# A change to a kernel

A Trainium2 kernel in raw Bass. Each change is traced through the code before it is run; then its result is given, and at the end why.

## The inputs

From the reference program:

~~~python
kernel_name = 'mk_decoder_preln_d2_seqx_r4_e046d4'
~~~

The reference program's inputs, by name, type and shape:

~~~text
x: float32 [4, 512, 512]
ctx_1024: float32 [4, 512, 256]
L0_attn_wq: float32 [2048, 512]
L0_attn_wk: float32 [512, 512]
L0_attn_wv: float32 [512, 512]
L0_attn_wo: float32 [512, 2048]
L0_xattn_Wq: float32 [128, 256]
L0_xattn_bq: float32 [128]
L0_xattn_Wk: float32 [128, 256]
L0_xattn_bk: float32 [128]
L0_ffn_lut: float32 [16]
L0_ffn_gate_idx: int32 [1376, 512]
L0_ffn_up_idx: int32 [1376, 512]
L0_ffn_down_idx: int32 [512, 1376]
L1_attn_W_attn: float32 [512, 1536]
L1_attn_W_proj: float32 [512, 512]
L1_attn_lambda_q1: float32 [512]
L1_attn_lambda_k1: float32 [512]
L1_attn_lambda_q2: float32 [512]
L1_attn_lambda_k2: float32 [512]
L1_xattn_in_proj_w: float32 [512, 256]
L1_xattn_conv_w: float32 [512, 4]
L1_xattn_conv_b: float32 [512]
L1_xattn_x_proj_w: float32 [48, 512]
L1_xattn_dt_proj_w: float32 [512, 16]
L1_xattn_dt_proj_b: float32 [512]
L1_xattn_A_log: float32 [512, 16]
L1_xattn_D: float32 [512]
L1_ffn_factors: float32 [8, 512, 512]
L1_ffn_bias: float32 [512]
~~~

## The kernel

This version passes the check below. Parts that the changes do not touch are left out, as marked.

~~~python
import math
from contextlib import ExitStack
import numpy as np
import concourse.bass as bass
from concourse import mybir
ALU = mybir.AluOpType
ACT = mybir.ActivationFunctionType
AX_X = mybir.AxisListType.X
F32 = mybir.dt.float32
F32R = mybir.dt.float32r
BF16 = mybir.dt.bfloat16
I32 = mybir.dt.int32
P = 128
B, T, D = 4, 512, 512
TT = T // P
KD = D // P
# ... lines 17 to 19 left out
HEADS, KV, HD = 16, 4, 128
REPS = HEADS // KV
# ... lines 22 to 27 left out
DH, DHD = 16, 16
# ... lines 29 to 35 left out
W_ALL = W_DOWN + OT * D
CHUNKS = 64
CH = W_ALL // CHUNKS
class Ring:
    def __init__(self, full, free, steps, last_steps=None):
        self.full, self.free = full, free
        self.place, self.per = self.deal(steps)
        self.last_place = self.place if last_steps is None else self.deal(last_steps)[0]
    def deal(self, steps):
        per, place = [0] * len(self.full), {}
        for n, step in enumerate(steps):
# ... lines 47 to 53 left out
    def at(self, step, i):
        b, nth = self.placed(step, i)
        return b, i * self.per[b] + nth + 1
# ... lines 57 to 61 left out
        for step in consumed:
# ... lines 63 to 66 left out
class Core:
    def __init__(self, nc):
        self.nc, self.taken = nc, []
    def sem(self, name):
        self.taken.append(self.nc.alloc_semaphore(name=name))
        return self.taken[-1]
    def sems(self, name, n):
        return [self.sem(f"{name}{k}") for k in range(n)]
# ... lines 75 to 78 left out
class Consts:
    def __init__(self, sb):
        self.ident = sb("ident", [P, P], F32)
        self.ident_bf = sb("ident_bf", [P, P], BF16)
        self.mask_bf = sb("mask_bf", [P, 2, 2 * P], BF16)
        self.minus_half = sb("minus_half", [P, TT], F32)
        self.ones = sb("ones", [P, D // DH], F32)
GATES_AHEAD = ("gate_0", "gate_1", "gate_2")
class Ahead:
    def __init__(self, sb, tag):
        self.tag = tag
        self.stats = sb(f"{tag}_stats", [P, TT, 6], F32)
        self.mean_var = sb(f"{tag}_mean_var", [P, TT, 2], F32)
        self.var_eps = sb(f"{tag}_var_eps", [P, TT], F32)
        self.rstd = sb(f"{tag}_rstd", [P, TT], F32)
# ... lines 94 to 97 left out
    def vector(self, dve, x, i):
        for tt in range(TT):
# ... lines 100 to 102 left out
        for tt in range(TT):
# ... lines 104 to 106 left out
        self.nc.vector.tensor_scalar(self.var_eps[:], self.mean_var[:, :, 1], EPS, None, ALU.add) \
            .then_inc(self.var_ready, 1)
    def gpsimd(self, pool, minus_half):
# ... lines 110 to 116 stand in the diff
        self.rstd_ready = core.sem(f"{tag}_ln_rstd")
        self.xn_ready = core.sem(f"{tag}_ln_xn")
        self.stats = sb(f"{tag}_stats", [P, TT, 6], F32)
# ... lines 120 to 126 stand in the diff
def wait_apart(eng, sem, value, waited):
    eng.wait_ge(sem, value)
# ... lines 129 to 133 left out
def norm_stats(nc, dve, norm, x, i):
    for tt in range(TT):
        last = nc.vector.bn_stats(norm.stats[:, tt, :], x[:, i, tt, :])
    last.then_inc(norm.stats_done, 1)
    wait_apart(dve, norm.stats_done, i * 2 + 1, norm.waited)
    for tt in range(TT):
        last = nc.vector.bn_aggr(norm.mean_var[:, tt, :], norm.stats[:, tt, :])
    last.then_inc(norm.stats_done, 1)
    dve.wait_ge(norm.stats_done, i * 2 + 2)
    nc.vector.tensor_scalar(norm.var_eps[:], norm.mean_var[:, :, 1], EPS, None, ALU.add) \
        .then_inc(norm.var_ready, 1)
# ... lines 145 to 151 stand in the diff
    dve.sem_inc(norm.stats_done, 2 * count)
    dve.sem_inc(norm.var_ready, count)
# ... lines 154 to 160 stand in the diff
    norm_stats(nc, dve, norm, x, i)
    norm_apply(nc, dve, norm, x, i)
# ... lines 163 to 166 left out
def norm_tensor(nc, pe, norm, ident, ring, banks, i, in_pass=None, tiles=range(KD)):
    pe.wait_ge(norm.xn_ready, (i + 1) * TT)
    for k in tiles:
        b, turn = ring.at(("xn", k), i if in_pass is None else in_pass)
# ... lines 171 to 177 stand in the diff
    loaded = core.sem("setup_loaded")
    mask_f = sb("mask_f", [P, 2, 2 * P], F32)
    with nc.Block() as block:
        @block.sync
        def _(sp):
            sp.dma_start(consts.ident[:], dram["identity"]).then_inc(loaded, 16)
# ... lines 184 to 187 left out
        def _(dve):
# ... lines 189 to 193 left out
class Lookup:
    PER_PASS = CHUNKS // B
    STEPS = 5
    GROUPS = (0, 4, 8, 11, PER_PASS)
    def __init__(self, core, sb, dram, scratch):
        self.nc, self.dram, self.scratch = core.nc, dram, scratch
        self.lut = sb("f_lut", [P, LUT], I32)
        self.lut_xor = sb("f_lut_xor", [P, LUT // 2], I32)
        self.idx = sb("f_idx", [P, 2, CH], I32)
        self.mask = sb("f_mask", [P, 4, CH], I32)
        self.picks = sb("f_picks", [P, LUT // 2, CH], I32)
        self.lut_in = core.sem("f_lut_in")
        self.lut_ready = core.sem("f_lut_ready")
        self.waited = core.sem("f_waited")
        self.idx_in = core.sems("f_idx_in", 2)
        self.step_done = core.sem("f_step")
        self.stored = core.sem("f_stored")
# ... lines 211 to 273 left out
def stage_window_attention(core, sb, psum, dram, x, consts, scratch):
# ... lines 275 to 278 left out
    wv = sb("a_wv", [P, KD, KV * HD], F32)
# ... lines 280 to 282 left out
    norm = Norm(core, sb, "a")
    xn_t = sb("a_xn_t", [P, KD, T], F32)
# ... lines 285 to 289 left out
    prob_t = sb("a_prob_t", [P, 2, 2, REPS * P], F32)
    out_t = sb("a_out_t", [P, TT, REPS * P], F32)
# ... lines 292 to 294 left out
    rsum = sb("a_rsum", [P, HEADS, TT], F32)
    banks = [psum(f"a_bank{b}", [P, 512], F32) for b in range(4)]
# ... lines 297 to 315 left out
    ring = Ring(core.sems("a_full", 4), core.sems("a_free", 4), steps(True), steps(False))
    first = Ring(core.sems("a_first_full", 4), core.sems("a_first_free", 4), xn_steps + proj(0))
    lookup = Lookup(core, sb, dram, scratch)
    w_in = {n: core.sem(f"a_in_{n}") for n in ("wk", "wv", "wo", "rope")}
# ... lines 320 to 339 left out
    with nc.Block() as block:
        @block.sync
        def _(sp):
# ... lines 343 to 352 left out
        def _(pe):
            start_at_one(pe, *rope_done, *exp_done, *ring.free, *first.free)
            def project(ring, i, g, steps):
                pe.wait_ge(wq_in[g], 16)
                for step in steps:
                    w = wk[:, :, g * HD:(g + 1) * HD] if step[0] == "k" else \
                        wq[:, :, (g * REPS + step[2]) * HD:(g * REPS + step[2] + 1) * HD]
                    b, turn = ring.at(step, i)
                    pe.wait_ge(ring.free[b], turn)
                    for k in range(KD):
                        mm = nc.tensor.matmul(banks[b][:], w[:, k, :], xn_t[:, k, :],
                                              start=(k == 0), stop=(k == KD - 1))
                    mm.then_inc(ring.full[b], 1)
            def scores(i, g, heads):
                for r in heads:
# ... lines 368 to 374 left out
                    for tt in range(TT):
# ... lines 376 to 378 left out
                        lo = P if tt == 0 else 0
# ... lines 380 to 383 left out
            def turn_probs(i, g, tt, prev):
                b, turn = ring.at(("turn", g, tt, prev), i)
                pe.wait_ge(ring.free[b], turn)
                lo = 0 if prev else P
# ... lines 388 to 391 left out
            def weigh(i, g, tt):
                ring.wait_free(pe, i, ("pv", g, tt),
                               consumed=[("turn", g, tt, prev) for prev in range(min(tt, 1) + 1)])
                b, _ = ring.at(("pv", g, tt), i)
# ... lines 396 to 409 left out
            def outputs(i, g):
                pe.wait_ge(w_in["wo"], 16)
                for tt in range(TT):
                    ring.wait_free(pe, i, ("wo", g, tt), consumed=[("pv", g, tt)])
                    b, _ = ring.at(("wo", g, tt), i)
# ... lines 415 to 459 left out
        def _(act):
# ... lines 461 to 482 left out
            def features(ring, i):
                for k in (1, 3):
                    take(("xn", k), i, xn_t[:, k, :], ring)
# ... lines 486 to 525 left out
        def _(dve):
# ... lines 527 to 546 left out
            def features(ring, i):
                for k in (0, 2):
                    take(("xn", k), i, xn_t[:, k, :], ring)
# ... lines 550 to 641 left out
        def _(pool):
# ... lines 643 to 680 left out
class WeightSplit:
    PIECES = 16
    SW = W_DOWN // PIECES
    AT = (((0, 1), (2, 3), (4, 5)), ((6, 7), (8, 9), (10, 11)), ((12, 13), (14, 15), ()), ((), (), ()))
    def __init__(self, core, sb, scratch):
        self.nc, self.scratch = core.nc, scratch
        self.raw = sb("w_raw", [P, 2, self.SW], F32)
        self.hi = sb("w_hi", [P, 2, self.SW], F32R)
        self.lo = sb("w_lo", [P, 2, self.SW], F32R)
        self.raw_in = core.sems("w_raw_in", 2)
        self.rounded = core.sems("w_rounded", 2)
        self.subtracted = core.sems("w_subtracted", 2)
        self.stored = core.sems("w_stored", 2)
# ... lines 694 to 708 left out
    def subtract(self, dve, pieces):
# ... lines 710 to 724 left out
def stage_context(core, sb, psum, dram, x, consts, scratch, ahead):
# ... lines 726 to 734 left out
    norm = Norm(core, sb, "b")
    xn_t = sb("b_xn_t", [P, KD, T], F32)
# ... lines 737 to 743 left out
    rsum = sb("b_rsum", [P, TT], F32)
    NB = 4
    banks = [psum(f"b_bank{b}", [P, 512], F32) for b in range(NB)]
# ... lines 747 to 751 left out
    ring = Ring(core.sems("b_full", NB), core.sems("b_free", NB), order)
# ... lines 753 to 797 left out
    with nc.Block() as block:
        @block.sync
        def _(sp):
# ... lines 801 to 813 left out
            for i in range(B):
# ... lines 815 to 822 left out
                sp.dma_start(scratch["delta"][i], delta[:]).then_inc(delta_stored, 16)
                sp.wait_ge(products, (i + 1) * ET)
                sp.dma_start(scratch["delta_u"][i], delta_u[:]).then_inc(delta_u_stored, 16)
# ... lines 826 to 830 left out
        def _(pe):
# ... lines 832 to 873 left out
            def turn_input(i):
                pe.wait_ge(norm.xn_ready, (i + 1) * TT)
                for k in range(KD):
# ... lines 877 to 883 stand in the diff
                for n in range(TT):
                    b = wait_free(ring, ("turn", i, n))
                    for m in range(TT):
                        mm = nc.tensor.transpose(banks[b][:, m * P:(m + 1) * P],
                                                 att[:, m, n * P:(n + 1) * P], consts.ident[:])
                    mm.then_inc(ring.full[b], 1)
            def weigh(i):
                for n in range(TT):
                    wait_consumed(ring, ("xn", i, n))
# ... lines 893 to 916 left out
        def _(act):
# ... lines 918 to 994 left out
        def _(dve):
# ... lines 996 to 1091 left out
        def _(pool):
# ... lines 1093 to 1119 left out
class Scan:
    N = 16 * 2 * B
    GROUPS = N // 4
    SLOTS = 5
    ROWS = 3
    def __init__(self, core, sb, psum, dram, scratch, consts):
        self.nc, self.dram, self.scratch, self.consts = core.nc, dram, scratch, consts
        self.a = sb("s_a", [P, ET, DS], F32)
        self.delta = sb("s_delta", [P, 2, 2, T], F32)
        self.delta_u = sb("s_delta_u", [P, 2, 2, T], F32)
        self.y = sb("s_y", [P, 2, T], F32)
        self.b_rows = sb("s_b_rows", [P, self.ROWS, 2, T], F32)
        self.c_parts = sb("s_c_parts", [P, T], F32R)
        self.c_raw = sb("s_c_raw", [P, T], F32)
        self.c_hi = sb("s_c_hi", [P, T], F32R)
        self.pick_raw = sb("s_pick_raw", [P, B * DS + 1], F32)
        self.c_pick = sb("s_c_pick", [P, B * DS], F32R)
        self.state = sb("s_state", [P, self.SLOTS, 2, T], F32)
        self.group = sb("s_group", [P, 2, 2, T], F32)
        self.decay = [psum(f"s_decay{k}", [P, T], F32) for k in range(2)]
        self.c_bank = [psum(f"s_c{k}", [P, T], F32) for k in range(2)]
        self.y_bank = [psum(f"s_y{k}", [P, T], F32) for k in range(2)]
        self.a_in = core.sem("s_a_in")
        self.a_step = core.sem("s_a_step")
        self.pick_in = core.sem("s_pick_in")
        self.delta_in = core.sems("s_delta_in", 2)
        self.delta_u_in = core.sems("s_delta_u_in", 2)
        self.y_in = core.sem("s_y_in")
        self.b_in = core.sems("s_b_in", self.ROWS)
        self.c_in = core.sem("s_c_in")
        self.picked = core.sem("s_picked")
        self.c_rounded = core.sem("s_c_rounded")
        self.c_split = core.sem("s_c_split")
        self.stored = core.sem("s_stored")
        self.decayed = core.sem("s_decayed")
        self.fed = core.sem("s_fed")
        self.scanned = core.sem("s_scanned")
        self.c_spread = core.sem("s_c_spread")
        self.weighed = core.sem("s_weighed")
        self.gathered = core.sem("s_gathered")
        self.summed = core.sem("s_summed")
        self.y_taken = core.sem("s_y_taken")
# ... lines 1162 to 1164 left out
        for part in range(2):
# ... lines 1166 to 1320 left out
def stage_ffn(core, sb, psum, dram, x, consts, scratch, ahead):
    nc = core.nc
    SLOTS = 4
    w_parts = sb("c_w_parts", [P, SLOTS, 2, 2 * KD * P], F32R)
    w_down = sb("c_w_down", [P, OT, D], F32)
    norm = Norm(core, sb, "c")
# ... lines 1327 to 1329 left out
    banks = [psum(f"c_bank{b}", [P, 512], F32) for b in range(2)]
    ahead["diff_first"].taken_in(core)
    full = core.sems("c_full", 2)
    free = core.sems("c_free", 2)
    w_in = core.sems("c_w_in", SLOTS)
    w_down_in = core.sem("c_w_down_in")
    xn_rounded = core.sem("c_xn_rounded")
    width = [min(P, INTER - o * P) for o in range(OT)]
    FILLS = 2 * OT
    SPLIT = ((0, 4), (4, 8), (8, OT))
    PARTS = len(SPLIT)
    XN_AT = FILLS + 2 * PARTS
    PIECES = FILLS + TT * PARTS + 1
# ... lines 1343 to 1354 left out
    def load_weights(eng, i, o):
        n = i * OT + o
        s, columns = n % SLOTS, slice(o * 2 * KD * P, o * 2 * KD * P + 2 * KD * width[o])
        for part, name in enumerate(("weights_hi", "weights_lo")):
            eng.dma_start(w_parts[:, s, part, 0:2 * KD * width[o]].bitcast(F32), scratch[name][:, columns]) \
                .then_inc(w_in[s], 16)
    with nc.Block() as block:
        @block.sync
        def _(sp):
# ... lines 1364 to 1368 left out
        def _(pe):
# ... lines 1370 to 1372 left out
            def features(i):
                pe.wait_ge(norm.xn_ready, (i + 1) * TT)
                for k in range(KD):
# ... lines 1376 to 1382 stand in the diff
                n = i * OT + o
# ... lines 1384 to 1386 left out
                if b == 0:
                    pe.wait_ge(w_in[n % SLOTS], (n // SLOTS + 1) * 32)
# ... lines 1389 to 1396 left out
            def down(i, tt, part):
# ... lines 1398 to 1402 left out
                pe.wait_ge(free[1], fill_turn(i, SPLIT[part][1] - 1) + 1)
# ... lines 1404 to 1424 left out
        def _(act):
            def features(i):
                for k in range(KD):
                    act.wait_ge(full[k % 2], xn_turn(i, k) + 1)
                    nc.scalar.copy(xn_parts[:, 0, k, :], banks[k % 2][:]).then_inc(xn_rounded, 1)
# ... lines 1430 to 1458 left out
        def _(dve):
            def features(i):
                for k in range(KD):
                    dve.wait_ge(xn_rounded, i * KD + k + 1)
                    nc.vector.tensor_tensor(xn_parts[:, 1, k, :], banks[k % 2][:], xn_parts[:, 0, k, :].bitcast(F32),
                                            ALU.subtract).then_inc(free[k % 2], 1)
# ... lines 1465 to 1496 left out
        def _(pool):
# ... lines 1498 to 1505 left out
            ahead["diff_first"].gpsimd(pool, consts.minus_half)
def stage_diff_attention(core, sb, psum, dram, x, consts, scratch, ahead):
    nc = core.nc
    E2 = 2 * DHD
# ... lines 1510 to 1523 stand in the diff
    ks = sb("d_ks", [P, DH, T], F32R)
    v = sb("d_v", [P, TT, D], F32)
    mx = sb("d_mx", [P, GROUPS, HG, TT], F32)
    neg_t = sb("d_neg_t", [HG * TT, P], F32R)
# ... lines 1528 to 1533 stand in the diff
    factor_sum = lam_v
    factor_in = core.sems("d_factor_in", 2)
    factor_added = core.sem("d_factor_added")
    factor_stored = core.sem("d_factor_stored")
    banks = [psum(f"d_bank{b}", [P, 512], F32) for b in range(4)]
# ... lines 1539 to 1546 left out
    def steps(more):
        order = []
        for g in range(GROUPS):
            rg, pg = (g + 1) % GROUPS, (g + 2) % GROUPS
# ... lines 1551 to 1557 left out
        return order + (v_steps if more else []) + [("out", tt) for tt in range(TT)]
    ring = Ring(core.sems("d_full", 4), core.sems("d_free", 4), steps(True), steps(False))
# ... lines 1560 to 1566 stand in the diff
    hi_done = core.sem("d_hi_done")
    stacked = core.sems("d_stacked", 2)
    max_in = core.sem("d_max_in")
    prob_used = core.sem("d_prob_used")
    score_full = core.sems("d_score_full", 2)
    exp_done = core.sems("d_exp_done", 2)
    acc_full = core.sem("d_acc_full")
    rsum_done = core.sem("d_rsum_done")
    acc_free = core.sem("d_acc_free")
    COPIES = 3 * HG * 16
    ones_row = core.sem("d_ones_row")
    for name in GATES_AHEAD:
        ahead[name].taken_in(core)
    FILLS = HG // 2 * TT
# ... lines 1581 to 1598 stand in the diff
                    sp.wait_ge(ring.free[b], turn + 1)
                    for block_, part in enumerate(parts):
                        for j in range(HG):
                            sp.dma_start(rows[block_ * E2:(block_ + 1) * E2, g * HG + j, :].bitcast(F32),
                                         part[j * E2:(j + 1) * E2, n, :].bitcast(F32)) \
                                .then_inc(stacked[n], 16)
            def load_factors(i, g):
                s = g % 2
                sp.wait_ge(max_in, (i * GROUPS + g) * 16 + 16)
                sp.wait_ge(factor_added, (i * GROUPS + g) * PER_PASS + 1 - (PER_PASS if g else 0))
                sp.dma_start(factor[:, s], dram["factors"][bass.ds(i * PER_PASS, PER_PASS), g * P:(g + 1) * P, :]
                             .rearrange("r p e -> p r e")).then_inc(factor_in[s], 16)
# ... lines 1611 to 1623 stand in the diff
            sp.dma_start(scratch["factor_sum"], factor_sum[:]).then_inc(factor_stored, 16)
            sp.wait_ge(factor_stored, 16)
# ... lines 1626 to 1645 stand in the diff
                    j, tt = m // TT, m % TT
                    b, turn = ring.at(("row", g, m), in_pass)
                    pe.wait_ge(ring.free[b], turn)
                    nc.tensor.matmul(banks[b][:], qs[0:3 * E2, g * HG + j, tt * P:(tt + 1) * P],
                                     ks[0:3 * E2, g * HG + j, :], start=True, stop=True) \
                        .then_inc(ring.full[b], 1)
            def negate(ring, in_pass, g):
                ring.wait_free(pe, in_pass, ("neg", g),
                               consumed=rows_steps(g, ROWS - TT, ROWS))
                b, _ = ring.at(("neg", g), in_pass)
                nc.tensor.transpose(banks[b][0:HG * TT, 0:P], mx[:, g, :, :].rearrange("p j t -> p (j t)"),
                                    consts.ident[:]).then_inc(ring.full[b], 1)
            def columns(n, g, st, half):
                if st == 0 and half == 0:
                    pe.wait_ge(max_in, n * 16 + 16)
                for s in range(2):
                    h = g * HG + 2 * half + s
                    pe.wait_ge(exp_done[s], n * FILLS + st * 2 + half + 1)
                    nc.tensor.matmul(score[s][:], ks[0:3 * E2 + 1, h, st * P:(st + 1) * P],
                                     qs[0:3 * E2 + 1, h, :], start=True, stop=True).then_inc(score_full[s], 1)
            def weigh(n, g, st, half):
                if half == 0:
                    if st == 0:
                        pe.wait_ge(acc_free, n + 1)
                    for s in range(2):
                        pe.wait_ge(exp_done[s], n * FILLS + st * 2 + 2 + 1)
# ... lines 1672 to 1676 left out
                if half:
                    mm.then_inc(prob_used if st < TT - 1 else acc_full, 1)
            def one_pass(i, more):
                for g in range(GROUPS):
                    n = i * GROUPS + g
                    rg, pg = (g + 1) % GROUPS, (g + 2) % GROUPS
# ... lines 1683 to 1686 left out
                    for st in range(TT):
                        if st == 0:
                            columns(n, g, 0, 1)
                        elif st < TT - 1:
                            columns(n, g, st + 1, 0)
# ... lines 1692 to 1698 stand in the diff
                        if st < TT - 1:
                            columns(n, g, st + 1, 1)
                        if st < 2 and rows_on:
                            rows(ring, i, rg, *ROWS_AT[2 * st + 1])
                        weigh(n, g, st, 1)
                        if st == 1 and rows_on:
# ... lines 1705 to 1710 stand in the diff
                        ring.wait_free(pe, i, consumed=xn_steps)
# ... lines 1712 to 1716 left out
                pe.wait_ge(acc_free, (i + 1) * GROUPS + 1)
                for tt in range(TT):
                    b, turn = ring.at(("out", tt), i)
                    pe.wait_ge(ring.free[b], turn)
                    for g in range(GROUPS):
                        mm = nc.tensor.matmul(banks[b][:], out_t[:, g, tt * P:(tt + 1) * P], wp[:, g, :],
                                              start=(g == 0), stop=(g == GROUPS - 1))
                    mm.then_inc(ring.full[b], 1)
# ... lines 1725 to 1735 stand in the diff
                pe.wait_ge(stacked[m], COPIES + 1)
            rows(first, 0, 0, 0, ROWS)
            negate(first, 0, 0)
            pe.wait_ge(ones_row, 1)
            columns(0, 0, 0, 0)
            first.wait_free(pe, 0, consumed=rows_steps(0, ROWS - TT, ROWS) + [("neg", 0)])
            passes(pe, one_pass)
# ... lines 1743 to 1752 stand in the diff
                nc.scalar.copy(v[:, tt, :], banks[b][:]).then_inc(ring.free[b], 1)
            def high(ring, in_pass, n, kind, g):
                m = "qk".index(kind)
# ... lines 1756 to 1760 left out
            def exponentials(n, st, half):
                if half == 0:
                    if st >= 2:
                        act.wait_ge(prob_used, n * (TT - 1) + st - 1 + 1)
# ... lines 1765 to 1768 left out
                for s in range(2):
                    act.wait_ge(score_full[s], n * FILLS + st * 2 + half + 1)
                    nc.scalar.activation(prob_t[:, st % 2, 2 * half + s, :], score[s][:], ACT.Exp) \
                        .then_inc(exp_done[s], 1)
            def one_pass(i, more):
                for g in range(GROUPS):
# ... lines 1775 to 1785 left out
                    if g == 1 and more:
                        features(ring, i)
                    if g + 1 < GROUPS:
                        exponentials(n + 1, 0, 0)
                if more:
# ... lines 1791 to 1815 stand in the diff
                    dve.wait_ge(ring.full[b], turn)
                    nc.vector.tensor_copy(v[:, tt, :], banks[b][:]).then_inc(ring.free[b], 1)
            def low(ring, in_pass, n, kind, g):
                m = "qk".index(kind)
# ... lines 1820 to 1843 left out
            def finish(n, g):
                dve.wait_ge(acc_full, n + 2)
                nc.vector.reciprocal(rsum[:], acc_sum[:]).then_inc(rsum_done, 1)
                dve.wait_ge(rsum_done, n + 1)
                nc.vector.scalar_tensor_tensor(out=out_t[:, g, :], in0=acc[:], scalar=1.0 - LAMBDA_INIT,
                                               in1=rsum[:], op0=ALU.mult, op1=ALU.mult).then_inc(acc_free, 1)
            def one_pass(i, more):
                for g in range(GROUPS):
                    n = i * GROUPS + g
                    rg, pg = (g + 1) % GROUPS, (g + 2) % GROUPS
# ... lines 1854 to 1859 stand in the diff
                        if half in (0, 2) and proj_on:
                            low(ring, i, n + 2, "q" if half == 0 else "k", pg)
                    if rows_on:
                        negated(ring, i, n + 1, rg)
# ... lines 1864 to 1872 stand in the diff
                for tt in range(TT):
                    b, turn = ring.at(("out", tt), i)
                    dve.wait_ge(ring.full[b], turn)
                    nc.vector.tensor_tensor(x[:, i, tt, :], banks[b][:], x[:, i, tt, :], ALU.add) \
# ... lines 1877 to 1883 stand in the diff
                                                     1.0, 0.0, ALU.mult, ALU.add, lam_s[:, n:n + 1])
            red.then_inc(lam_step, 1)
            dve.wait_ge(lam_step, 3)
            nc.vector.tensor_tensor(lam_s[:, 4:5], lam_s[:, 2:3], lam_s[:, 3:4], ALU.subtract) \
# ... lines 1888 to 1892 left out
            nc.vector.tensor_tensor(coef[:], rowsel[:, 0:1], lam_s[:, 5:6], ALU.subtract).then_inc(lam_step, 1)
# ... lines 1894 to 1902 left out
        def _(pool):
# ... lines 1904 to 1909 left out
            def add_factors(i, g):
                s = g % 2
                pool.wait_ge(factor_in[s], (i * (GROUPS // 2) + g // 2) * 16 + 16)
                for r in range(PER_PASS):
                    pool.wait_ge(factor_added, (i * GROUPS + g) * PER_PASS + r + 1)
                    nc.gpsimd.tensor_tensor(factor_sum[:, g, :], factor_sum[:, g, :], factor[:, s, r, :], ALU.add) \
                        .then_inc(factor_added, 1)
            def one_pass(i, more):
                for g in range(GROUPS):
# ... lines 1919 to 1921 left out
                    if g == 0 and more:
# ... lines 1923 to 1934 stand in the diff
    gate_norm = Norm(core, sb, "g")
# ... lines 1936 to 1938 left out
    y_in = core.sems("g_y_in", B)
    silu_done = core.sem("g_silu")
    gated = core.sem("g_gated")
    norm = Norm(core, sb, "r")
    factors = sb("r_factors", [P, KD, D], F32)
    bias = sb("r_bias", [P, D], F32)
    xn_t = sb("r_xn_t", [P, KD, T], F32)
# ... lines 1946 to 1949 left out
    banks = [psum(f"r_bank{b}", [P, 512], F32) for b in range(8)]
# ... lines 1951 to 1953 left out
    ring = Ring(core.sems("r_full", 8), core.sems("r_free", 8), gate_steps + out_steps + xn_steps, out_steps)
    first = Ring(core.sems("r_first_full", 8), core.sems("r_first_free", 8), gate_steps + xn_steps)
# ... lines 1956 to 1960 left out
    with nc.Block() as block:
        @block.sync
        def _(sp):
# ... lines 1964 to 1968 left out
            sp.dma_start(y[:, 0], scratch["y"][0]).then_inc(y_in[0], 16)
            sp.dma_start(factors[:], scratch["factor_sum"]).then_inc(factors_in, 16)
            sp.dma_start(bias[:], dram["bias"].rearrange("(o e) -> o e", o=1).broadcast_to([P, D])) \
                .then_inc(bias_in, 16)
            for b in range(1, B):
                sp.dma_start(y[:, b], scratch["y"][b]).then_inc(y_in[b], 16)
# ... lines 1975 to 1977 left out
        def _(pe):
# ... lines 1979 to 2007 left out
        def _(act):
            def silu(i):
# ... lines 2010 to 2016 stand in the diff
                    act.wait_ge(ring.full[b], turn)
                    nc.scalar.copy(xn_t[:, k, :], banks[b][:]).then_inc(ring.free[b], 1)
# ... lines 2019 to 2028 left out
        def _(pool):
            def gate(ring, in_pass, i, before=True):
# ... lines 2031 to 2034 left out
                for et in range(ET):
                    pool.wait_ge(silu_done, i * ET + et + 2)
# ... lines 2037 to 2061 left out
        def _(dve):
# ... lines 2063 to 2072 left out
            def norm_gate(i):
                dve.wait_ge(silu_done, i * ET + 1)
# ... lines 2075 to 2099 left out
            norm_vector(nc, dve, norm, x, 0)
            passes(dve, one_pass)
def program(nc, dram):
    scratch = {
# ... lines 2104 to 2109 stand in the diff
        "weights_lo": nc.dram_tensor("ffn_weights_lo", [P, W_ALL], F32, kind="Internal").ap(),
        "y": nc.dram_tensor("scan_y", [B, P, ET, T], F32, kind="Internal").ap(),
    }
    with ExitStack() as whole:
        core = Core(nc)
        def keeper(stack):
            return (lambda n, s, d: stack.enter_context(nc.sbuf_tensor(n, s, d)),
                    lambda n, s, d: stack.enter_context(nc.psum_tensor(n, s, d)))
        sb, _ = keeper(whole)
        x = sb("x_res", [P, B, TT, D], F32)
        consts = Consts(sb)
        ahead = {name: Ahead(sb, name) for name in ("ffn_first", "diff_first") + GATES_AHEAD}
# ... lines 2122 to 2132 left out
def laid_out(v):
# ... lines 2134 to 2155 left out
    out["idx"] = c(np.concatenate([a[:, :, o * P:(o + 1) * P].reshape(P, -1) for o in range(OT) for a in (gate, up)]
                                  + [tiles(down)], axis=1))
    w = v["L1_attn_W_attn"].reshape(D, 3 * D)
    part = lambda n: w[:, n * (D // 2):(n + 1) * (D // 2)].reshape(D, DH, DHD)
# ... lines 2160 to 2165 stand in the diff
    cos, sin = np.cos(freqs).T.astype(np.float32), np.sin(freqs).T.astype(np.float32)
    out["cos2"], out["sin2"] = c(np.concatenate([cos, cos])), c(np.concatenate([-sin, sin]))
# ... lines 2168 to 2170 left out
    seen = np.stack([own, own | ((col < P) & (row + P - col <= WINDOW))])
# ... lines 2172 to 2175 left out
def kernel(**inputs):
# ... lines 2177 to 2180 left out
    dram = {n[3:]: nc.dram_tensor(n, a.shape, mybir.dt.from_np(a.dtype), kind="ExternalInput").ap()
            for n, a in arrays.items()}
    dram["out"] = nc.dram_tensor("out", [B, T, D], F32, kind="ExternalOutput").ap()
    program(nc, dram)
    return run_bass_kernel_spmd(nc, [arrays], core_ids=[0]).results[0]["out"]
~~~

## The check

Each version is built for the chip and then run in the instruction-level simulator with its race detector on. The run must end, and the outputs must be finite and agree with the reference within bounds. A version can fail by a data race, a semaphore race, a deadlock, NaN or inf, wrong values, a read of memory that it has not written, or a refusal by the build. The simulator fills memory that was never written with NaN and refuses most reads of bytes that still belong to an earlier tile.

## Change 1, to the kernel above

~~~diff
--- before.py
+++ after.py
@@ -110,7 +110,7 @@
         pool.wait_ge(self.var_ready, 1)
         self.nc.gpsimd.tensor_tensor(self.rstd[:], self.var_eps[:], minus_half[:], ALU.pow)
 class Norm:
-    def __init__(self, core, sb, tag):
+    def __init__(self, core, sb, tag, xn=None):
         self.stats_done = core.sem(f"{tag}_ln_stats")
         self.waited = core.sem(f"{tag}_ln_waited")
         self.var_ready = core.sem(f"{tag}_ln_var")
@@ -120,7 +120,10 @@
         self.mean_var = sb(f"{tag}_mean_var", [P, TT, 2], F32)
         self.var_eps = sb(f"{tag}_var_eps", [P, TT], F32)
         self.rstd = sb(f"{tag}_rstd", [P, TT], F32)
-        self.xn = sb(f"{tag}_xn", [P, TT, D], F32)
+        if xn is None:
+            tile = sb(f"{tag}_xn", [P, TT, D], F32)
+            xn = [tile[:, tt, :] for tt in range(TT)]
+        self.xn = xn
 def start_at_one(eng, *sems):
     for sem in sems:
         eng.sem_inc(sem, 1)
@@ -145,7 +148,7 @@
 def norm_apply(nc, dve, norm, x, i):
     dve.wait_ge(norm.rstd_ready, i + 1)
     for tt in range(TT):
-        nc.vector.tensor_scalar(norm.xn[:, tt, :], x[:, i, tt, :], norm.mean_var[:, tt, 0:1],
+        nc.vector.tensor_scalar(norm.xn[tt], x[:, i, tt, :], norm.mean_var[:, tt, 0:1],
                                 norm.rstd[:, tt:tt + 1], ALU.subtract, ALU.mult) \
             .then_inc(norm.xn_ready, 1)
 def norm_skip(dve, norm, count):
@@ -154,7 +157,7 @@
     dve.sem_inc(norm.rstd_ready, count)
 def norm_ahead(nc, norm, ahead, x, i):
     for tt in range(TT):
-        nc.vector.tensor_scalar(norm.xn[:, tt, :], x[:, i, tt, :], ahead.mean_var[:, tt, 0:1],
+        nc.vector.tensor_scalar(norm.xn[tt], x[:, i, tt, :], ahead.mean_var[:, tt, 0:1],
                                 ahead.rstd[:, tt:tt + 1], ALU.subtract, ALU.mult) \
             .then_inc(norm.xn_ready, 1)
 def norm_vector(nc, dve, norm, x, i):
@@ -171,7 +174,7 @@
         pe.wait_ge(ring.free[b], turn)
         for tt in range(TT):
             mm = nc.tensor.transpose(banks[b][:, tt * P:(tt + 1) * P],
-                                     norm.xn[:, tt, k * P:(k + 1) * P], ident[:])
+                                     norm.xn[tt][:, k * P:(k + 1) * P], ident[:])
         mm.then_inc(ring.full[b], 1)
 def stage_setup(core, sb, dram, x, consts):
     nc = core.nc
@@ -877,7 +880,7 @@
                     b = wait_free(ring, ("xn", i, k))
                     for tt in range(TT):
                         mm = nc.tensor.transpose(banks[b][:, tt * P:(tt + 1) * P],
-                                                 norm.xn[:, tt, k * P:(k + 1) * P], consts.ident[:])
+                                                 norm.xn[tt][:, k * P:(k + 1) * P], consts.ident[:])
                     mm.then_inc(ring.full[b], 1)
             def turn_attention(i):
                 pe.wait_ge(att_ready, (i + 1) * TT)
@@ -1376,7 +1379,7 @@
                     wait_free(k % 2, xn_turn(i, k))
                     for tt in range(TT):
                         mm = nc.tensor.transpose(banks[k % 2][:, tt * P:(tt + 1) * P],
-                                                 norm.xn[:, tt, k * P:(k + 1) * P], consts.ident[:])
+                                                 norm.xn[tt][:, k * P:(k + 1) * P], consts.ident[:])
                     mm.then_inc(full[k % 2], 1)
             def fill(i, j):
                 o, b = j // 2, j % 2
@@ -1510,14 +1513,14 @@
     HG = P // E2
     GROUPS = DH // HG
     VD = D // DH
-    w = sb("d_w", [P, KD, 3 * D], F32)
+    unit = sb("d_unit", [P, 2, 2, KD * P], F32R)
+    wv = sb("d_wv", [P, 2, KD, D], F32R)
     wp = sb("d_wp", [P, KD, D], F32)
     lam_v = sb("d_lam_v", [P, 4, D], F32)
     lam_s = sb("d_lam_s", [P, 6], F32)
     rowsel = sb("d_rowsel", [P, 2], F32)
     coef = sb("d_coef", [P, 1], F32)
-    norm = Norm(core, sb, "d")
-    xn_t = sb("d_xn_t", [P, KD, T], F32)
+    xn_t = sb("d_xn_t", [P, 2, KD, T], F32R)
     hi = sb("d_hi", [P, 2, T], F32R)
     lo = sb("d_lo", [P, 2, T], F32R)
     qs = sb("d_qs", [P, DH, T], F32R)
@@ -1528,6 +1531,20 @@
     prob_t = sb("d_prob_t", [P, 2, HG, T], F32)
     rsum = sb("d_rsum", [P, T], F32)
     out_t = sb("d_out_t", [P, GROUPS, T], F32)
+    norm = Norm(core, sb, "d", xn=[rsum[:]] + [out_t[:, g, :] for g in range(1, GROUPS)])
+    PARTS_AT = {("q", 0): unit[:, 0], ("k", 0): unit[:, 1]}
+    for n, step in enumerate([("q", 1), ("k", 1), ("q", 2), ("k", 2), ("q", 3), ("k", 3)]):
+        rows, h = (qs, 2 * HG + 2 * n) if n < HG else (ks, 3 * HG + 2 * (n - HG))
+        PARTS_AT[step] = rows[:, h:h + 2, :]
+    PIECES = [(kind, g) for g in range(2) for kind in "qk"] + [("v", k) for k in range(KD)] \
+        + [(kind, g) for g in range(2, GROUPS) for kind in "qk"]
+    TERMS = ((0, 0), (1, 0), (0, 1))
+    raw = prob_t[:].rearrange("p s j t -> p (s j) t")
+    SLOTS = 2 * HG
+    def parts_of(piece):
+        return wv[:, :, piece[1], :] if piece[0] == "v" else PARTS_AT[piece]
+    def unit_of(kind, g):
+        return "qk".index(kind) * GROUPS + g
     PER_PASS = RANK // B
     assert PER_PASS == 2 and GROUPS == KD
     factor = sb("d_factor", [P, 2, PER_PASS, D], F32)
@@ -1560,7 +1577,13 @@
     first = Ring(core.sems("d_first_full", 4), core.sems("d_first_free", 4),
                  xn_steps + [("q", 0), ("k", 0), ("q", 1), ("k", 1)] + v_steps
                  + rows_steps(0, 0, ROWS) + [("neg", 0)])
-    w_in = core.sems("d_in_w", 4)
+    wp_in = core.sem("d_in_wp")
+    raw_in = core.sems("d_raw_in", SLOTS)
+    w_rounded = core.sem("d_w_rounded")
+    w_split = core.sem("d_w_split")
+    w_stored = core.sem("d_w_stored")
+    unit_in = core.sems("d_unit_in", 2)
+    xn_rounded = core.sem("d_xn_rounded")
     lam_in = core.sem("d_in_lam")
     lam_step = core.sem("d_lam_step")
     waited = core.sem("d_waited")
@@ -1581,18 +1604,34 @@
     with nc.Block() as block:
         @block.sync
         def _(sp):
-            def load_part(n):
-                part = slice(n * D, (n + 1) * D)
-                sp.dma_start(w[:, :, part], dram["d_w"].rearrange("(k p) o -> p k o", p=P)[:, :, part]) \
-                    .then_inc(w_in[n], 16)
-            load_part(0)
+            def load_raw(m):
+                kind, n = PIECES[m]
+                if m >= SLOTS:
+                    sp.wait_ge(w_split, m - SLOTS + 1)
+                source = dram["d_w"][n * P:(n + 1) * P, 2 * D:3 * D] if kind == "v" else \
+                    dram["d_units"][:, unit_of(kind, n), :]
+                sp.dma_start(raw[:, m % SLOTS, :], source).then_inc(raw_in[m % SLOTS], 16)
+            def store_parts(m):
+                sp.wait_ge(w_split, m + 1)
+                sp.dma_start(scratch["diff_parts"][:, unit_of(*PIECES[m])], parts_of(PIECES[m]).bitcast(F32)) \
+                    .then_inc(w_stored, 16)
+            def load_unit(ring, in_pass, kind, after, g):
+                b, turn = ring.at((kind, after), in_pass)
+                sp.wait_ge(ring.full[b], turn)
+                m = "qk".index(kind)
+                sp.dma_start(unit[:, m].bitcast(F32), scratch["diff_parts"][:, unit_of(kind, g)]) \
+                    .then_inc(unit_in[m], 16)
+            for m in range(4):
+                load_raw(m)
             for n, name in enumerate(("lq1", "lk1", "lq2", "lk2")):
                 sp.dma_start(lam_v[:, n, :], dram[name].rearrange("(o l) -> o l", o=1).broadcast_to([P, D])) \
                     .then_inc(lam_in, 16)
             sp.dma_start(rowsel[:], dram["rowsel"]).then_inc(lam_in, 16)
-            load_part(1)
-            load_part(2)
-            sp.dma_start(wp[:], dram["d_wp"].rearrange("(k p) o -> p k o", p=P)).then_inc(w_in[3], 16)
+            for m in range(4, SLOTS):
+                load_raw(m)
+            sp.dma_start(wp[:], dram["d_wp"].rearrange("(k p) o -> p k o", p=P)).then_inc(wp_in, 16)
+            for m in range(SLOTS, len(PIECES)):
+                load_raw(m)
             def stack(ring, in_pass, g):
                 for n, (rows, parts) in enumerate(((qs, (hi, lo, hi)), (ks, (hi, hi, lo)))):
                     b, turn = ring.at(("qk"[n], g), in_pass)
@@ -1611,13 +1650,23 @@
             def one_pass(i, more):
                 for g in range(GROUPS):
                     if more or g + 2 < GROUPS:
-                        stack(ring, i, (g + 2) % GROUPS)
+                        pg = (g + 2) % GROUPS
+                        if more or g + 3 < GROUPS:
+                            for kind in "qk":
+                                load_unit(ring, i, kind, pg, (pg + 1) % GROUPS)
+                        stack(ring, i, pg)
                     if g < GROUPS - 1:
                         load_factors(i, g + 1)
                     elif more:
                         load_factors(i + 1, 0)
             for g in range(2):
                 stack(first, 0, g)
+            for m, piece in enumerate(PIECES):
+                if piece[0] != "v":
+                    store_parts(m)
+            sp.wait_ge(w_stored, 16 * 2 * GROUPS)
+            for kind in "qk":
+                load_unit(first, 0, kind, 1, 2)
             load_factors(0, 0)
             passes(sp, one_pass)
             sp.wait_ge(factor_added, RANK * KD + 1)
@@ -1626,20 +1675,23 @@
         @block.tensor
         def _(pe):
             start_at_one(pe, *exp_done, acc_free, *stacked, prob_used, acc_full, *ring.free, *first.free)
-            def project(ring, in_pass, kind, g):
+            def project(ring, in_pass, kind, g, parts):
                 b, turn = ring.at((kind, g), in_pass)
                 pe.wait_ge(ring.free[b], turn)
-                lo = "qk".index(kind) * D + g * P
-                for k in range(KD):
-                    mm = nc.tensor.matmul(banks[b][:], w[:, k, lo:lo + P], xn_t[:, k, :],
-                                          start=(k == 0), stop=(k == KD - 1))
+                for n, (wp_, xp) in enumerate(TERMS):
+                    for k in range(KD):
+                        w = parts[:, wp_, k * P:(k + 1) * P]
+                        mm = nc.tensor.matmul(banks[b][:], w, xn_t[:, xp, k, :], start=(n == 0 and k == 0),
+                                              stop=(n == len(TERMS) - 1 and k == KD - 1))
                 mm.then_inc(ring.full[b], 1)
             def values(ring, in_pass, tt):
                 b, turn = ring.at(("v", tt), in_pass)
                 pe.wait_ge(ring.free[b], turn)
-                for k in range(KD):
-                    mm = nc.tensor.matmul(banks[b][:], xn_t[:, k, tt * P:(tt + 1) * P],
-                                          w[:, k, 2 * D:3 * D], start=(k == 0), stop=(k == KD - 1))
+                for n, (wp_, xp) in enumerate(TERMS):
+                    for k in range(KD):
+                        mm = nc.tensor.matmul(banks[b][:], xn_t[:, xp, k, tt * P:(tt + 1) * P], wv[:, wp_, k, :],
+                                              start=(n == 0 and k == 0),
+                                              stop=(n == len(TERMS) - 1 and k == KD - 1))
                 mm.then_inc(ring.full[b], 1)
             def rows(ring, in_pass, g, a, z):
                 for m in range(a, z):
@@ -1692,7 +1744,8 @@
                         if st < 2 and rows_on:
                             rows(ring, i, rg, *ROWS_AT[2 * st])
                         if st < 2 and proj_on:
-                            project(ring, i, "qk"[st], pg)
+                            pe.wait_ge(unit_in[st], (n + 1) * 16)
+                            project(ring, i, "qk"[st], pg, unit[:, st])
                         if st == 0:
                             columns(n, g, 1, 0)
                         weigh(n, g, st, 0)
@@ -1705,6 +1758,8 @@
                             negate(ring, i, rg)
                     if g == 1 and more:
                         norm_tensor(nc, pe, norm, consts.ident, ring, banks, i + 1, in_pass=i)
+                    if g + 2 == GROUPS:
+                        pe.wait_ge(ones_row, 2)
                     if g + 1 < GROUPS:
                         columns(n + 1, g + 1, 0, 0)
                     if g == 1 and more:
@@ -1725,11 +1780,11 @@
             norm_tensor(nc, pe, norm, consts.ident, first, banks, 0)
             first.wait_free(pe, 0, consumed=xn_steps)
             for g in range(2):
-                for n, kind in enumerate("qk"):
-                    pe.wait_ge(w_in[n], 16)
-                    project(first, 0, kind, g)
-            for n in (2, 3):
-                pe.wait_ge(w_in[n], 16)
+                for kind in "qk":
+                    pe.wait_ge(w_split, PIECES.index((kind, g)) + 1)
+                    project(first, 0, kind, g, PARTS_AT[kind, g])
+            pe.wait_ge(w_split, PIECES.index(("v", KD - 1)) + 1)
+            pe.wait_ge(wp_in, 16)
             for tt in range(TT):
                 values(first, 0, tt)
             for m in range(2):
@@ -1743,10 +1798,15 @@
         @block.scalar
         def _(act):
             def features(ring, in_pass):
-                for k in (1, 3):
+                for k in range(KD):
                     b, turn = ring.at(("xn", k), in_pass)
                     act.wait_ge(ring.full[b], turn)
-                    nc.scalar.copy(xn_t[:, k, :], banks[b][:]).then_inc(ring.free[b], 1)
+                    nc.scalar.copy(xn_t[:, 0, k, :], banks[b][:]).then_inc(xn_rounded, 1)
+            def round_pieces(a, z):
+                for m in range(a, z):
+                    act.wait_ge(raw_in[m % SLOTS], (m // SLOTS + 1) * 16)
+                    hi_part = parts_of(PIECES[m])[:, 0, :]
+                    nc.scalar.copy(hi_part, raw[:, m % SLOTS, :]).then_inc(w_rounded, 1)
             def values(ring, in_pass, tt):
                 b, turn = ring.at(("v", tt), in_pass)
                 act.wait_ge(ring.full[b], turn)
@@ -1791,25 +1851,31 @@
                     values(ring, i, 1)
                     exponentials((i + 1) * GROUPS, 0, 0)
                     values(ring, i, 3)
+            round_pieces(0, 2)
             features(first, 0)
+            round_pieces(2, 4)
             for n in range(2):
                 act.wait_ge(lam_step, 1)
                 nc.scalar.activation(lam_s[:, 2 + n:3 + n], lam_s[:, n:n + 1], ACT.Exp).then_inc(lam_step, 1)
             act.wait_ge(lam_step, 6)
             for g in range(2):
-                for kind in "qk":
+                for n, kind in enumerate("qk"):
                     high(first, 0, g, kind, g)
+                    at = KD + 2 * (2 * g + n)
+                    round_pieces(at, at + 2)
             for tt in (1, 3):
                 values(first, 0, tt)
+            act.wait_ge(w_split, len(PIECES))
             exponentials(0, 0, 0)
             passes(act, one_pass)
         @block.vector
         def _(dve):
-            def features(ring, in_pass):
-                for k in (0, 2):
-                    b, turn = ring.at(("xn", k), in_pass)
-                    dve.wait_ge(ring.full[b], turn)
-                    nc.vector.tensor_copy(xn_t[:, k, :], banks[b][:]).then_inc(ring.free[b], 1)
+            def features(ring, in_pass, i):
+                for k in range(KD):
+                    b, _ = ring.at(("xn", k), in_pass)
+                    dve.wait_ge(xn_rounded, i * KD + k + 1)
+                    nc.vector.tensor_tensor(xn_t[:, 1, k, :], banks[b][:], xn_t[:, 0, k, :].bitcast(F32),
+                                            ALU.subtract).then_inc(ring.free[b], 1)
             def values(ring, in_pass):
                 for tt in (0, 2):
                     b, turn = ring.at(("v", tt), in_pass)
@@ -1854,6 +1920,9 @@
                     rows_on, proj_on = more or g + 1 < GROUPS, more or g + 2 < GROUPS
                     if g:
                         finish(n - 1, g - 1)
+                    if g == 1 and more:
+                        dve.wait_ge(acc_free, n + 1)
+                        norm_apply(nc, dve, norm, x, i + 1)
                     for half in range(4):
                         if rows_on:
                             maxima(ring, i, rg, *ROWS_AT[half])
@@ -1864,9 +1933,9 @@
                     if not more and g < len(GATES_AHEAD):
                         ahead[GATES_AHEAD[g]].vector(dve, x, g)
                     if g == 0 and more:
-                        norm_vector(nc, dve, norm, x, i + 1)
+                        norm_stats(nc, dve, norm, x, i + 1)
                     if g == 1 and more:
-                        features(ring, i)
+                        features(ring, i, i + 1)
                 finish(i * GROUPS + GROUPS - 1, GROUPS - 1)
                 if more:
                     values(ring, i)
@@ -1877,7 +1946,7 @@
                         .then_inc(ring.free[b], 1)
             norm_skip(dve, norm, 1)
             norm_ahead(nc, norm, ahead["diff_first"], x, 0)
-            features(first, 0)
+            features(first, 0, 0)
             dve.wait_ge(lam_in, 16 * 5)
             for n in range(2):
                 red = nc.vector.tensor_tensor_reduce(lam_v[:, 2 * n, :], lam_v[:, 2 * n, :], lam_v[:, 2 * n + 1, :],
@@ -1923,12 +1992,26 @@
                         norm_gpsimd(nc, pool, norm, consts.minus_half, i + 1)
                     if not more and g < len(GATES_AHEAD):
                         ahead[GATES_AHEAD[g]].gpsimd(pool, consts.minus_half)
+            def split_pieces(a, z):
+                for m in range(a, z):
+                    pool.wait_ge(w_rounded, m + 1)
+                    hi_part, lo_part = (parts_of(PIECES[m])[:, part, :] for part in range(2))
+                    nc.gpsimd.tensor_tensor(lo_part, raw[:, m % SLOTS, :], hi_part.bitcast(F32), ALU.subtract) \
+                        .then_inc(w_split, 1)
+            split_pieces(0, 4)
+            pool.wait_ge(w_split, 4)
             pool.wait_ge(norm.xn_ready, TT)
-            nc.gpsimd.memset(ks[3 * E2:3 * E2 + 1, :, :].bitcast(F32), 1.0).then_inc(ones_row, 1)
+            nc.gpsimd.memset(ks[3 * E2:3 * E2 + 1, 0:3 * HG, :].bitcast(F32), 1.0).then_inc(ones_row, 1)
+            pool.wait_ge(ones_row, 1)
+            split_pieces(4, len(PIECES))
             store_maxima(first, 0, 0)
+            pool.wait_ge(w_split, len(PIECES))
             pool.wait_ge(lam_step, 3)
             pool.wait_ge(ones_row, 1)
             nc.gpsimd.memset(factor_sum[:], 0.0).then_inc(factor_added, 1)
+            pool.wait_ge(factor_added, 1)
+            pool.wait_ge(w_stored, 16 * 2 * GROUPS)
+            nc.gpsimd.memset(ks[3 * E2:3 * E2 + 1, 3 * HG:, :].bitcast(F32), 1.0).then_inc(ones_row, 1)
             passes(pool, one_pass)
 def stage_gate_and_mix(core, sb, psum, dram, x, consts, scratch, ahead):
     nc = core.nc
@@ -2010,7 +2093,7 @@
                 act.wait_ge(gate_norm.xn_ready, (i + 1) * TT)
                 act.wait_ge(gated, i * ET + 1)
                 for et in range(ET):
-                    nc.scalar.activation(z[:, et, :], gate_norm.xn[:, et, :], ACT.Silu).then_inc(silu_done, 1)
+                    nc.scalar.activation(z[:, et, :], gate_norm.xn[et], ACT.Silu).then_inc(silu_done, 1)
             def features(ring, in_pass):
                 for k in range(KD):
                     b, turn = ring.at(("xn", k), in_pass)
@@ -2104,6 +2187,7 @@
         "bc": nc.dram_tensor("scan_bc", [B, 2 * DS, T], F32, kind="Internal").ap(),
         "delta": nc.dram_tensor("scan_delta", [B, P, ET, T], F32, kind="Internal").ap(),
         "delta_u": nc.dram_tensor("scan_delta_u", [B, P, ET, T], F32, kind="Internal").ap(),
+        "diff_parts": nc.dram_tensor("diff_parts", [P, 2 * KD, 2, KD * P], F32, kind="Internal").ap(),
         "factor_sum": nc.dram_tensor("mix_factors", [P, KD, D], F32, kind="Internal").ap(),
         "weights": nc.dram_tensor("ffn_weights", [P, W_ALL], I32, kind="Internal").ap(),
         "weights_hi": nc.dram_tensor("ffn_weights_hi", [P, W_ALL], F32, kind="Internal").ap(),
@@ -2160,6 +2244,7 @@
     out["d_w"] = c(np.concatenate([np.concatenate([part(0), part(2)], axis=2).reshape(D, D),
                                    np.concatenate([part(1), part(3)], axis=2).reshape(D, D),
                                    w[:, 2 * D:]], axis=1))
+    out["d_units"] = c(out["d_w"][:, :2 * D].reshape(KD, P, 2 * KD, P).transpose(1, 2, 0, 3).reshape(P, 2 * KD, KD * P))
     half = HD // 2
     inv_freq = (1.0 / np.float32(10000.0) ** (np.arange(half, dtype=np.float32) / np.float32(half)))
     freqs = np.outer(np.arange(T, dtype=np.float32), inv_freq.astype(np.float32))
~~~

### Trace

1. Hunks in order.
- Norm and its users: `xn` becomes a list of per-`tt` views; indexing only.
- Diff-attention buffers: `w` is replaced by `unit` and `wv`; `xn_t` gains a hi/lo axis (F32R); `norm.xn` aliases `rsum` and `out_t[:, 1..3]`; `PARTS_AT` parks weight parts in `qs`/`ks`; `raw` aliases `prob_t`.
- Semaphores: `w_in` is replaced by `wp_in`, `raw_in[8]`, `w_rounded`, `w_split`, `w_stored`, `unit_in[2]`, `xn_rounded`.
- SP: `load_raw`, `store_parts`, `load_unit`, and a wait on `w_stored`.
- PE: three-term `project`/`values`; waits on `unit_in`, `ones_row >= 2`, `w_split`, `wp_in`.
- ACT: `features` over all k, `round_pieces`, and a wait on `w_split >= 12`.
- DVE: `features` subtracts; `norm_apply` moves to g == 1.
- Pool: `split_pieces`; the ones memset is split in two.
- Host: scratch `diff_parts`, input `d_units`.

2. Constants. E2 = 32, HG = 4, GROUPS = 4, SLOTS = 8. PIECES: q0 k0 q1 k1 (0-3), v0-v3 (4-7), q2 k2 q3 k3 (8-11). `PARTS_AT`: q1 = qs[8:10], k1 = qs[10:12], q2 = qs[12:14], k2 = qs[14:16], q3 = ks[12:14], k3 = ks[14:16], on all 128 partitions. Each is [P, 2, 512], matching `unit[:, m]`. `raw` is [P, 8, 512].

3. Space in KiB per partition. Added: unit 8, wv 16, xn_t 16, total 40. Removed: w 24, xn 8, xn_t 8, total 40. The net change is zero.

4. Values. `d_units[p, kind*4+g, k*P+c] = d_w[k*P+p, (kind*4+g)*P+c]`, the old `w[:, k, lo:lo+P]`. TERMS give hi·hi, lo·hi and hi·lo, and `start` is set only on the first matmul. The v piece n is rows n*P.. of columns 2D:3D, as before. The indices agree.

5. Raw slots. Pieces 8-11 reuse slots 0-3 after `w_split >= m-7`. Pool increments `w_split` in order after `w_rounded >= m+1`, so both readers of the slot are finished. Each slot has its own semaphore, and ACT waits for 32 on the second use. The first `exponentials` write into `prob_t` follows `act.wait_ge(w_split, 12)`, which closes the alias.

6. Prologue deadlock? ACT rounds 0-1, runs features, rounds 2-3, then waits `lam_step >= 6`. DVE features needs `xn_rounded` only. Pool splits 0-3 without depending on lam. ACT then runs `high(q0)` (needs `w_split >= 1`) with rounds 4-5, k0 with 6-7, q1 with 8-9, k1 with 10-11 (`at` = 4, 6, 8, 10). Raw 8-11 are issued by SP before `stack(first, 0)`, needing `w_split` up to 4. `high` for g = 1 presumably depends on the stack of g = 0; its body is left out. SP reaches that stack after raw 11. Pool's `split_pieces(4, 12)` precedes `store_maxima`, and needs only ACT's rounds. SP stacks g = 0, 1, then stores with `w_split` up to 12. PE `columns(0,0,0,0)` needs `max_in`, from `store_maxima`, after the splits. No cycle appears in the printed lines.

7. Are the parked parts overwritten before they are stored? Stacks of groups 0, 1 write heads 0-7 only. Groups 2, 3 are stacked in `one_pass`, after `sp.wait_ge(w_stored, 128)`: eight stores × 16, so only the full count passes. PE reads q1/k1 from qs[8:12] in `project(first, ..., 1)`. `stack(first, 0, 1)` waited on `first.free` for those steps, and that follows the projection. `unit` is overwritten by `load_unit(first, 0, kind, 1, 2)` after `w_stored` and `first.full` for (kind, 1), an increment attached to a matmul later than the q0/k0 reads. Closed.

8. Unit stream. The prologue load gives `unit_in` = 16 holding unit 2; PE at n = 0 has pg = 2 and waits 16. SP at g waits `ring.full` for (kind, pg) and loads pg+1: n = 1 waits 32 for unit 3, n = 2 waits 48 for unit 0. Last pass: n = 12 waits 208, SP at g = 0 loads unit 3 (224), n = 13 waits 224, and no further load follows. One load per semaphore is in flight, since the next needs the projection that waited on it.

9. Row 96 of `ks`. The first memset covers heads 0-11; the second covers 12-15 after `w_stored >= 128`, so the stores have read q3/k3. `pe.wait_ge(ones_row, 2)` at g = 2 precedes `columns` of group 3. Stacks write partitions 0-95. The first `columns` wait on `ones_row >= 1` can be met only by the first memset, since Pool waits on it before the second.

10. Row 96 of `qs` holds the negated maxima, written by `store_maxima` (left out). For group 2 (heads 8-11) that write follows `negate`, rows and the group 2 stack, all after `w_stored`. Group 1's maxima go to heads 4-7, which hold no parts. Closed by that chain, as far as the printed waits show.

11. Alias of `norm.xn` with `rsum` and `out_t[1..3]`. Writer: `norm_apply` at g = 1 after `dve.wait_ge(acc_free, n + 1)`. `acc_free` starts at 1; `finish(n-1)` makes it n+1, so the read of `rsum` in that finish is complete. Do PE's reads of `out_t` from pass i-1 precede? DVE waited `ring.full` for every ("out", tt) at the end of pass i-1. Does the later overwrite by `finish(n, 1)` race with the transposes? It runs at g = 2, after DVE `features(ring, i, i+1)`, which waits `xn_rounded >= (i+1)*4+4`; ACT increments that after `ring.full` of the last transpose. Do DVE's own writes of xn complete first? The transposes waited `xn_ready`. In pass 0, `finish(0, 0)` writes `rsum` after `features(first, 0, 0)`. Closed.

12. `xn_t` overwritten while PE still projects? ACT writes part 0 after `ring.full[("xn", k)]`, from transposes issued after the g = 1 projections; matmuls complete in program order per the Trainium skill, TensorE: Matmul & The Clock Gate. DVE writes part 1 after ACT. PE then waits `consumed=xn_steps`, freed by DVE after both parts. The counts run 1-4 in the prologue and 5-8 in pass 0, matching `i*KD+k+1`.

13. PSUM. ACT reads bank b for k, then DVE reads it after `xn_rounded`; ACT's next copy uses the bank of k+1. Four consecutive steps over four banks should differ, but `deal` is partly left out. DVE takes one PSUM input.

14. Legality. Pool's `tensor_tensor` has SBUF operands only, all starting at partition 0, and waits on `w_rounded`. Every DMA of the change is F32 to F32, through `bitcast` where the tile is F32R, so HWDGE needs no cast. F32R outputs from Pool, and F32R tiles filled by DMA: the Trainium skill does not say whether the build restricts these, so a risk remains. `norm_apply` at g = 1 waits `rstd_ready >= i+2`, given by Pool at g = 0 after `var_ready`.

15. Weighing. No printed line shows an unordered access, a count mismatch or a cycle. The riskiest new access is the aliased `norm.xn` write over `rsum` and `out_t`, closed by `dve.wait_ge(acc_free, n + 1)` and the `xn_rounded` chain; next come the parked parts, closed by `sp.wait_ge(w_stored, 16 * 2 * GROUPS)`. Residual risk lies in left-out bodies and F32R rules. The forecast is a pass.

Verdict before the run: it passes the check (chance of passing: 66 in 100).

### Result

The version failed with a data race.

~~~text
RaceCondition: Serialization hazard (Pool instruction with Q7 core 0 writing SBUF partitions 96-111 then Pool instruction with Q7 core 6 writing SBUF partitions 96-111): the earlier instruction is Pool instruction #725 and engine Pool is only synchronized with Pool instructions through #724 when the current instruction issues; two Q7 cores both reading, or both writing, the same 16 SBUF partitions at the same time can corrupt data and hang the Pool engine (seen on trn2 hardware). Make the Pool engine wait for the earlier instruction's completion before it issues the current one.
Earlier instruction:
I-14381 :  PL Memset wait:S[d_w_stored]>=128 out=[dt.float32@d_ks_set+792576:[[8192, 1], [1, 2048]]] mode=Const constant=1065353216  update:S[d_ones_row]++1
Current instruction:
I-14401 :  PL TensorTensor wait:S[d_factor_added]>=R[Pool_tmp_14398] out=[dt.float32@d_lam_v_set:[[2048, 128], [1, 512]]] in=[dt.float32@d_lam_v_set:[[2048, 128], [1, 512]], dt.float32@d_factor_set:[[2048, 128], [1, 512]]] op=AluOpType.add  update:S[d_factor_added]++1
~~~

## Trying a fix

The message pairs Pool memset #725 with the next Pool `tensor_tensor`. The memset is the new one over `ks[3 * E2:3 * E2 + 1, 3 * HG:, :]`. It starts at partition 96, so Q7 core 0 writes partitions 96-111. The `tensor_tensor` in `add_factors` starts at partition 0, so core 6 writes them. Between the two, Pool waits only for `factor_in` and `factor_added`, and the memset increments `ones_row`; Pool is therefore synchronized through #724 alone. Change 1 guards the first ones memset with `pool.wait_ge(ones_row, 1)` but adds the second without its own wait. A repair can make Pool wait for the second increment before its next compute instruction. Placed just before `passes(pool, one_pass)`, one wait covers every later one. The other printed changes of start partition already have waits.

~~~diff
--- before.py
+++ after.py
@@ -2013,4 +2013,5 @@
             pool.wait_ge(w_stored, 16 * 2 * GROUPS)
             nc.gpsimd.memset(ks[3 * E2:3 * E2 + 1, 3 * HG:, :].bitcast(F32), 1.0).then_inc(ones_row, 1)
+            pool.wait_ge(ones_row, 2)
             passes(pool, one_pass)
 def stage_gate_and_mix(core, sb, psum, dram, x, consts, scratch, ahead):
~~~

The two memsets are the only increments of `ones_row`, so a count of 2 means that #725 has completed, and both are earlier on Pool, so the new wait cannot deadlock. It changes no buffer, no other count and no space. The remaining risk is a second fault in the passes that this one hid, in the `unit` stream or the aliased `norm.xn`; the printed waits appear to order both. A pass is likely. Chance of passing: 84 in 100.

The patched version passed the check.

The run confirms that the added wait cures the fault and that no second one stood behind it in this check; the patched version was not run on a chip. Nothing of the change is given up. Pool holds its first compute instruction of the passes until the one-row memset has finished. "Pool waits only for `factor_in` and `factor_added`" and "the only increments of `ones_row`" hold for the printed lines; some Pool lines are left out.

## Why change 1 failed

The bytes of the two instructions differ, so no data dependency decides the case. The rule is that two Q7 cores must not both read, or both write, the same 16 partitions at once. It comes from the message; the Trainium skill, GPSIMD Engine Reference, adds that consecutive Pool instructions are no barrier between cores. Before the change the only printed memset of this row was followed by `pool.wait_ge(ones_row, 1)`, ahead of the `factor_sum` memset.

The trace in hindsight. Step 9 examined the second memset against the stores before it and PE's read after it, then closed with "since Pool waits on it before the second". It never asked which Pool instruction follows the second memset. Step 14 checked Pool's operands but not its neighbours. Neither step considered that Pool instructions on different bytes can need ordering.

The diff showed the pattern: `pool.wait_ge(w_split, 4)` before the first memset, `pool.wait_ge(ones_row, 1)` after it, `pool.wait_ge(factor_added, 1)` before the second. These are Pool waiting on its own instructions where the bytes on either side of the wait do not overlap. After the second memset no such wait stood, and the printed `add_factors` has none on `ones_row`.

Step 15's "No printed line shows an unordered access" was therefore false. So was its placing of the residual risk in left-out bodies and F32R rules, since the missing wait shows in the printed diff. Step 10 placed `qs` row 96 in `store_maxima` although that body is left out; it did not affect the result. The counts in steps 3, 7, 8 and 12 recount correctly, and the patched version left them all as they were.

To carry over. When a change adds a Pool instruction on a narrow partition range, such as a one-partition memset, check that Pool has waited for its completion before the next Pool instruction that makes the same kind of access, a read after a read or a write after a write, in the same group of 16 partitions through another core, even in another tensor, and follow the stream into the loop that comes after.
